# A change to a kernel

A Trainium2 kernel in raw Bass. Each change is traced through the code before it is run; then its result is given, and at the end why.

## The inputs

From the reference program:

~~~python
kernel_name = 'mk_hybrid_d1_jaxref_r4_5baa11'
~~~

The reference program's inputs, by name, type and shape:

~~~text
L0_attn_a_x: float32 [1, 4096, 256]
L0_attn_a_Wi: float32 [256, 256]
L0_attn_a_bi: float32 [256]
L0_attn_a_Wf: float32 [256, 256]
L0_attn_a_bf: float32 [256]
L0_attn_a_Wo: float32 [256, 256]
L0_attn_a_bo: float32 [256]
L0_attn_a_Ws: float32 [256, 256]
L0_attn_a_bs: float32 [256]
L0_attn_a_gamma: float32 [256]
L0_attn_a_beta: float32 [256]
L0_attn_b_Wq: float32 [256, 256]
L0_attn_b_bq: float32 [256]
L0_attn_b_Wk: float32 [256, 256]
L0_attn_b_bk: float32 [256]
L0_attn_b_Wv: float32 [256, 256]
L0_attn_b_bv: float32 [256]
L0_attn_b_Wo: float32 [256, 256]
L0_attn_b_bo: float32 [256]
L0_ffn_W_r: float32 [256, 256]
L0_ffn_W_k: float32 [256, 256]
L0_ffn_W_v: float32 [256, 256]
L0_ffn_mu_r: float32 [256]
L0_ffn_mu_k: float32 [256]
~~~

## The kernel

This version passes the check below. Parts that the changes do not touch are left out, as marked.

~~~python
from contextlib import ExitStack
import numpy as np
import concourse.bass as bass
# ... lines 4 to 9 stand in the diff
P = 128
TOKENS, DIM = 4096, 256
CHUNK = 512
CHUNKS = TOKENS // CHUNK
TT = CHUNK // P
CT = DIM // P
HEADS, HD = 16, 16
HG = 4
GROUPS = HEADS // HG
EPS = 1e-5
# ... lines 20 to 47 stand in the diff
    order = []
    for t in range(CHUNKS + 2):
# ... lines 50 to 53 left out
def attention_order():
    def pe_ns(n):
        return 3 + n / 2.4
    def act_ns(n):
        return 50 + n / 1.2
    def dve_ns(n):
        return 64 + n / 0.96
# ... lines 61 to 71 stand in the diff
    order = []
    pe = act = dve = 0.0
    slot_free, bank_free = [0.0, 0.0], [0.0, 0.0, 0.0]
    shift_at, placed_at, exp_at, copied_at = {}, {}, {}, {}
    jobs = scored = summed = made = 0
    made_work = 0
    shifted = outs = 0
    def job(cost):
        nonlocal pe, jobs
        pe = max(pe, slot_free[jobs % 2]) + cost
        jobs += 1
        return pe + SEEN
    while summed < len(tiles) or outs < len(STEPS):
        s_now = tiles[scored // HG][0] if scored < HG * len(tiles) else len(STEPS) - 1
        can = {}
# ... lines 87 to 92 left out
                can["scores"] = max(bank_free[scored % 3], placed_at[tiles[scored // HG][0]])
# ... lines 94 to 102 left out
        after = min(s + 1, len(STEPS) - 1)
# ... lines 104 to 107 left out
        kind = ready[0] if ready else min((k for k in rank if k in can), key=lambda k: can[k])
        if kind == "pv" and late and "max" in can and can["max"] <= pe + WORTH:
# ... lines 110 to 116 stand in the diff
            made_work += widths[made]
            made += 1
            if made in upto:
                dve += 1500
                shift_at[upto.index(made)] = dve
# ... lines 122 to 136 stand in the diff
            exp_at[scored // HG] = act + (MASKING if n < CHUNK or j == STEPS[s][1] * TT else 0)
            scored += 1
# ... lines 139 to 155 left out
def build(nc, x, Wi, bi, Wf, bf, Wo_gate, bo_gate, Ws, bs, gamma, beta, WqT, bq, WkT, bk, WvT, bv, WoT, bo,
          WrT, WkfT, WvfT, mu_r, mu_k, out):
    with ExitStack() as ctx:
        def sb(name, shape, dt=F32):
            return ctx.enter_context(nc.sbuf_tensor(name, shape, dt))
        def sem(name):
            return ctx.enter_context(nc.semaphore(name))
        weights = {n: sb("w_" + n, [P, CT, DIM]) for n in
                   ("f", "i", "s", "o", "r", "k", "v", "aq", "ak", "av", "ao")}
        gamma_b, beta_b, bv_b, bo_b = (sb(n, [P, DIM]) for n in ("gamma_b", "beta_b", "bv_b", "bo_b"))
        cols = sb("cols", [P, 10, CT])
        COL = {n: k for k, n in enumerate(("f", "i", "s", "o", "aq", "ak", "mu_r", "mu_k", "om_r", "om_k"))}
        ident = sb("ident", [P, P])
# ... lines 169 to 184 stand in the diff
        def blk(n, k=1):
            return arena[:, n * BLK:(n + k) * BLK]
        def tok(n):
            return blk(n).rearrange("p (t d) -> p t d", t=TT)
        def chan(n):
            return blk(n).rearrange("p (k t) -> p k t", k=CT)
# ... lines 191 to 194 left out
        a_h = [chan(n) for n in (10, 11)]
        a_x1 = [tok(n) for n in (12, 13)]
# ... lines 197 to 209 stand in the diff
        c_x = [tok(n) for n in (0, 1, 2, 3)]
        c_aT, c_xr, c_xk, c_k = (chan(n) for n in (4, 5, 6, 7))
# ... lines 212 to 215 left out
        def slot(n):
            return psum[:, n * SLOT:(n + 1) * SLOT]
        def slot_chan(n):
            return slot(n).rearrange("p (k t) -> p k t", k=CT)
        def slot_tok(n):
            return slot(n).rearrange("p (t d) -> p t d", t=TT)
# ... lines 222 to 229 stand in the diff
        consts_ready = sem("consts_ready")
        job_full = sem("job_full")
        z_ready, i_ready, rkv_ready = sem("z_ready"), sem("i_ready"), sem("rkv_ready")
        dve_step, pool_step = sem("dve_step"), sem("pool_step")
        stats_ready, rstd_ready = sem("stats_ready"), sem("rstd_ready")
        xn1_ready, x1T_ready = sem("xn1_ready"), sem("x1T_ready")
        f_ready, s_ready, o_ready = sem("f_ready"), sem("s_ready"), sem("o_ready")
        is_ready, h_ready, y_ready = sem("is_ready"), sem("h_ready"), sem("y_ready")
        x1_ready, xn2_ready, x2T_ready = sem("x1_ready"), sem("xn2_ready"), sem("x2T_ready")
        mix_ready, r_ready, relu_ready, k2_ready = (sem(n) for n in ("mix_ready", "r_ready", "relu_ready",
# ... lines 240 to 247 stand in the diff
        q_loaded = [sem(f"q_loaded{b}") for b in range(Q_RING)]
        m_full = sem("m_full")
        span_reduced, attn_ready = sem("span_reduced"), sem("attn_ready")
        scored, exp_done, masked, pv_done = sem("scored"), sem("exp_done"), sem("masked"), sem("pv_done")
        shift_ready, shift_placed = sem("shift_ready"), sem("shift_placed")
        o_copied = sem("o_copied")
        c_loaded = [sem(f"c_loaded{b}") for b in range(4)]
        aT_ready, xn4_ready, x4T_ready = sem("aT_ready"), sem("xn4_ready"), sem("x4T_ready")
        c_mix, c_r_ready, c_relu, c_k2 = sem("c_mix"), sem("c_r_ready"), sem("c_relu"), sem("c_k2")
        c_out, stored = sem("c_out"), sem("stored")
        c_stats, c_rstd = sem("c_stats"), sem("c_rstd")
        c_full = sem("c_full")
        c_rkv, c_x3 = sem("c_rkv"), sem("c_x3")
# ... lines 261 to 264 left out
        last_tile = []
        for g, c in STEPS:
# ... lines 267 to 272 stand in the diff
        def _(sp):
            def load_x(c):
                if c >= 3:
                    sp.wait_ge(x1_ready, c - 2)
                sp.dma_start(a_x[c % 3], rows(x, c)).then_inc(x_loaded[c % 3], 16)
            def vector(dst, v, s):
                sp.dma_start(cols[:, COL[dst], :], v.rearrange("(k p) -> p k", p=P),
# ... lines 280 to 302 stand in the diff
                vector(n, b, gates_loaded)
            load_x(1)
            load_x(2)
            for n, w in (("r", WrT), ("k", WkfT), ("v", WvfT), ("aq", WqT), ("ak", WkT), ("av", WvT), ("ao", WoT)):
# ... lines 307 to 346 stand in the diff
                if c >= 4:
                    sp.wait_ge(stored, 16 * (c - 3))
                sp.dma_start(c_x[c % 4], rows(x2_dram, c)).then_inc(c_loaded[c % 4], 16)
            sp.wait_ge(scored, HG * last_tile[-CHUNKS - 1])
# ... lines 351 to 359 left out
        def _(pool):
            steps = [0]
            def settle(ins):
                steps[0] += 1
                ins.then_inc(pool_step, 1)
                pool.wait_ge(pool_step, steps[0])
            lns = [0]
            def rstd_of(ready, done, first):
# ... lines 368 to 371 left out
                nc.gpsimd.tensor_tensor(rstd[:, n % 2, :], var_eps[:, n % 2, :], minus_half[:],
                                        ALU.pow).then_inc(done, 1)
# ... lines 374 to 376 left out
            def const(ins):
# ... lines 378 to 384 stand in the diff
            settle(nc.gpsimd.memset(mask_b[:], 0.0))
# ... lines 386 to 399 stand in the diff
                if 0 <= t - 2 < CHUNKS:
                    rstd_of(stats_ready, rstd_ready, 0)
                if t < CHUNKS:
                    pool.wait_ge(s_ready, t + 1)
                    nc.gpsimd.tensor_tensor(a_i[:], a_i[:], a_s[:], ALU.mult).then_inc(is_ready, 1)
# ... lines 405 to 415 stand in the diff
            leave(pool)
            for item in ORDER:
                if item[0] == "scores" and item[4] == HG - 1:
                    _, s, j, tile, _ = item
# ... lines 420 to 432 left out
        def _(act):
            def take(name, c):
                n = FIRST_N[name, c]
                act.wait_ge(job_full, n + 1)
                return n % 4
            for t in range(CHUNKS + 2):
# ... lines 439 to 477 left out
                if 0 <= b < CHUNKS:
# ... lines 479 to 481 left out
                    act.activation(a_x2T[(b + 1) % 2][:, :, 0:1], slot_chan(n)[:, :, CHUNK - 1:CHUNK], ACT.Copy)
# ... lines 483 to 502 stand in the diff
            for item in ORDER:
                if item[0] == "max":
                    jobs += 1
# ... lines 506 to 527 stand in the diff
                    act.wait_ge(pv_done, item[1] + 1)
                    act.activation(oT[:, s % 2], pv_bank, ACT.Copy).then_inc(o_copied, 1)
# ... lines 530 to 556 left out
        def _(dve):
            steps = [0]
            def settle(ins):
                steps[0] += 1
                ins.then_inc(dve_step, 1)
                dve.wait_ge(dve_step, steps[0])
# ... lines 563 to 577 left out
            def take(name, c):
                n = FIRST_N[name, c]
                dve.wait_ge(job_full, n + 1)
                return n % 4
# ... lines 582 to 593 left out
            def over_tokens(v):
# ... lines 595 to 607 stand in the diff
                        dve.wait_ge(x2_stored, 16 * (b - 1))
# ... lines 609 to 633 left out
                    ins.then_inc(h_ready, 1)
# ... lines 635 to 649 stand in the diff
                        bv_b[:].rearrange("p (a h d) -> p a h d", a=1, d=HD).to_broadcast([P, TT, HEADS, HD]),
                        ALU.add).then_inc(v_ready, 1)
                if t + 1 < CHUNKS:
                    dve.wait_ge(x_loaded[(t + 1) % 3], 16 * ((t + 1) // 3 + 1))
                    normalize(a_xn1[(t + 1) % 2], a_x[(t + 1) % 3], stats_ready, rstd_ready, 0)\
# ... lines 655 to 683 stand in the diff
                    s = item[1]
# ... lines 685 to 691 stand in the diff
                    nc.vector.tensor_tensor(
# ... lines 693 to 702 left out
            for t in range(CHUNKS + 2):
                a, b, c = t, t - 1, t - 2
# ... lines 705 to 711 stand in the diff
                    nc.vector.tensor_tensor(c_r, c_r, slot_tok(n), ALU.mult).then_inc(c_rkv, 1)
                    dve.wait_ge(c_rkv, c + 1)
                    nc.vector.tensor_tensor(c_x[c % 4], c_x[c % 4], c_r, ALU.add).then_inc(c_out, 1)
                if a < CHUNKS:
# ... lines 716 to 719 left out
                    nc.vector.tensor_tensor(x3, x3, slot_tok(n), ALU.add).then_inc(c_x3, 1)
                    dve.wait_ge(c_x3, a + 1)
                    normalize(c_xn4, x3, c_stats, c_rstd, first_lns).then_inc(xn4_ready, 1)
        @block.tensor
# ... lines 724 to 730 stand in the diff
                if m >= 4:
                    name, c = jobs[m - 4]
                    pe.wait_ge(read[name], {"q": 2 * c + 1, "kk": 2 * c + 2}.get(name, c + 1))
# ... lines 734 to 746 left out
            def tokens_out(n, w, src):
                for j in range(TT):
                    for k in range(CT):
# ... lines 750 to 756 stand in the diff
                    pe.wait_ge(y_ready, c + 1)
                    for j in range(TT):
                        for k in range(CT):
                            ins = nc.tensor.transpose(slot_tok(n)[:, j, k * P:(k + 1) * P],
                                                      a_o[:, k, j * P:(j + 1) * P], ident[:])
# ... lines 762 to 768 stand in the diff
                elif name == "x1T":
# ... lines 770 to 774 left out
                elif name in ("f", "i", "s", "o"):
                    if name == "f":
# ... lines 777 to 782 stand in the diff
                elif name == "x2T":
                    pe.wait_ge(xn2_ready, c + 1)
# ... lines 785 to 790 stand in the diff
                elif name == "v":
# ... lines 792 to 798 stand in the diff
            reads = []
            spans_sent = 0
            def claim_m(read, value):
                if len(reads) >= 2:
                    pe.wait_ge(*reads[-2])
                reads.append((read, value))
# ... lines 805 to 857 stand in the diff
                    s = next(k for k, e in enumerate(last_tile) if tile < e)
# ... lines 859 to 906 left out
def kernel(L0_attn_a_x, L0_attn_a_Wi, L0_attn_a_bi, L0_attn_a_Wf, L0_attn_a_bf, L0_attn_a_Wo, L0_attn_a_bo,
# ... lines 908 to 918 left out
    for name, a in zip(_INS, given):
        a = np.ascontiguousarray(a)
        arrays[f"in_{name}"] = a
        args.append(nc.dram_tensor(f"in_{name}", a.shape, mybir.dt.from_np(a.dtype), kind="ExternalInput").ap())
# ... lines 923 to 926 left out
~~~

## The check

Each version is built for the chip and then run in the instruction-level simulator with its race detector on. The run must end, and the outputs must be finite and agree with the reference within bounds. A version can fail by a data race, a semaphore race, a deadlock, NaN or inf, wrong values, a read of memory that it has not written, or a refusal by the build. The simulator fills memory that was never written with NaN and refuses most reads of bytes that still belong to an earlier tile.

## Change 1, to the kernel above

~~~diff
--- before.py
+++ after.py
@@ -4,6 +4,8 @@
 from concourse import mybir
 F32 = mybir.dt.float32
 BF16 = mybir.dt.bfloat16
+F16 = mybir.dt.float16
+I32 = mybir.dt.int32
 ALU = mybir.AluOpType
 ACT = mybir.ActivationFunctionType
 AX = mybir.AxisListType
@@ -20,28 +22,35 @@
 SCALE = HD ** -0.5
 MASKED = -1e30
 SLOT = CT * CHUNK
-Q_PARTS = (0, 0, 1, 0, 2, 1)
-K_PARTS = (0, 1, 0, 2, 0, 1)
+Q_PARTS = (0, 0, 1)
+K_PARTS = (0, 1, 0)
+PAIRS = HG // 2
+HALF = P // 2
 SCORE_ROWS = HD * len(Q_PARTS)
-MAX_ROWS = 3 * HG
+MAX_ROWS = 2
 STACK = SCORE_ROWS + MAX_ROWS
+QK_SCALE = 2.0 ** 8
+ROW_UNIT = 2.0 ** 15
+TOP = 2.0 ** 15
+EXPONENT = 0x7F800000
 VW = HD + 1
 SHIFT_AHEAD = 1
 SEEN, FREED = 230, 150
 MASKING = 900
+PLACING = 3500
 WORTH = 500
 RANK = ["scores", "pv", "max"]
 Q_RING = 4
-SPAN = 1024
-AHEAD = 8 * SPAN
+SPAN = 512
+AHEAD = 16 * SPAN
 STEPS = [(g, c if g % 2 == 0 else CHUNKS - 1 - c) for g in range(GROUPS) for c in range(CHUNKS)]
 def first_jobs():
     order = []
     for t in range(CHUNKS + 2):
         for name, c in (("yT", t - 1), ("r", t - 2), ("k", t - 2), ("x1T", t), ("kv", t - 2), ("f", t), ("i", t),
-                        ("s", t), ("o", t), ("x3T", t - 2), ("x2T", t - 1), ("q", t - 2), ("kk", t - 2),
+                        ("s", t), ("o", t), ("bound", t), ("x3T", t - 2), ("x2T", t - 1), ("q", t - 2), ("kk", t - 2),
                         ("v", t - 2)):
-            if 0 <= c < CHUNKS:
+            if 0 <= c < (1 if name == "bound" else CHUNKS):
                 order.append((name, c))
     return order
 def last_jobs():
@@ -61,11 +70,11 @@
     maxima = []
     for s, (g, c) in enumerate(STEPS):
         for qt in range(TT):
-            for h in range(HG):
+            for u in range(PAIRS):
                 keys = (c * TT + qt + 1) * P
                 for a in range(0, keys, SPAN):
-                    maxima.append((s, qt, h, a, min(a + SPAN, keys)))
-    widths = [m[4] - m[3] for m in maxima]
+                    maxima.append((s, qt, u, a, min(a + SPAN, keys)))
+    widths = [2 * (m[4] - m[3]) for m in maxima]
     upto = [sum(1 for m in maxima if m[0] <= s) for s in range(len(STEPS))]
     work = [sum(widths[:n]) for n in upto]
     tiles = [(s, j) for s, (g, c) in enumerate(STEPS) for j in range(TT * (c + 1))]
@@ -110,7 +119,7 @@
             kind = "scores" if "scores" in ready else "max"
         if kind == "max":
             m = maxima[made]
-            seen = job(pe_ns(widths[made]) + 60)
+            seen = job(pe_ns(widths[made] // 2) + 60)
             dve = max(dve, seen) + dve_ns(widths[made])
             slot_free[(jobs - 1) % 2] = dve + FREED
             order.append(("max", *m))
@@ -122,15 +131,15 @@
         elif kind == "shift":
             pe = max(pe, can["shift"])
             seen = job(240)
-            act = max(act, seen) + HG * act_ns(CHUNK)
+            act = max(act, seen) + act_ns(CHUNK)
             slot_free[(jobs - 1) % 2] = act + FREED
-            placed_at[shifted] = act + FREED
+            placed_at[shifted] = act + PLACING
             order.append(("shift", shifted))
             shifted += 1
         elif kind == "scores":
             s, j = tiles[scored // HG]
             n = CHUNK - max(0, j - STEPS[s][1] * TT) * P
-            pe = max(pe, can["scores"]) + pe_ns(n)
+            pe = max(pe, can["scores"]) + pe_ns(n) / 2
             order.append(("scores", s, j, scored // HG, scored % HG))
             act = max(act, pe + SEEN) + act_ns(n)
             bank_free[scored % 3] = act + FREED
@@ -169,16 +178,23 @@
         ident_b = sb("ident_b", [P, P], BF16)
         mask_b = sb("mask_b", [P, P], BF16)
         v_aug = sb("v_aug", [P, TOKENS // P, HEADS, VW])
-        q_stack = sb("q_stack", [P, Q_RING, HG, CHUNK], BF16)
-        head_rows = sb("head_rows", [P, HG, CHUNK], BF16)
+        q_stack = sb("q_stack", [P, Q_RING, PAIRS, CHUNK], F16)
+        unit_rows = sb("unit_rows", [MAX_ROWS, CHUNK], F16)
+        shift_rows = sb("shift_rows", [HG * MAX_ROWS, 2, CHUNK], F16)
+        ones = sb("ones", [P, P])
+        ident_h = sb("ident_h", [P, P], F16)
+        bound = sb("bound", [P, 4])
+        bound_pow = sb("bound_pow", [P, 4])
+        bound_exp = sb("bound_exp", [P, 4])
+        qk_scale = sb("qk_scale", [P, 2])
         stats = sb("stats", [P, TT, 6])
         mean_var = sb("mean_var", [P, 2, TT, 2])
         var_eps = sb("var_eps", [P, 2, TT])
         rstd = sb("rstd", [P, 2, TT])
         minus_half = sb("minus_half", [P, TT])
         span_max = sb("span_max", [P, 2, TT * HG, TOKENS // SPAN])
-        neg_max = sb("neg_max", [P, 3, TT * HG])
-        shift_parts = sb("shift_parts", [P, 2, TT * HG, 3], BF16)
+        neg_max = sb("neg_max", [P, TT * HG])
+        shift_parts = sb("shift_parts", [P, 2, TT * HG, MAX_ROWS], F16)
         inv_sum = sb("inv_sum", [P, 2, TT, HG])
         BLK = TT * DIM
         arena = sb("arena", [P, 31 * BLK + 8])
@@ -197,13 +213,13 @@
         a_xn2, a_xn3 = tok(14), tok(15)
         a_xr, a_xk, a_x3T, a_k = (chan(n) for n in (16, 17, 18, 19))
         a_r = tok(20)
-        a_qf, a_kf = chan(21), chan(22)
-        a_qp, a_kp = (arena[:, n * BLK:n * BLK + 3 * BLK // 2].bitcast(BF16).rearrange(
-            "p (r k t) -> p r k t", r=3, k=CT) for n in (23, 25))
+        w_squared = blk(21).rearrange("p (w k d) -> p w k d", w=2, k=CT)
+        bias_rows = arena[:, 22 * BLK:22 * BLK + 2 * DIM].rearrange("p (w d) -> p w d", w=2)
+        a_qp, a_kp = (blk(n).bitcast(F16).rearrange("p (r k t) -> p r k t", r=2, k=CT) for n in (23, 25))
         WT = CHUNK + 1
         a_x2T = [arena[:, 27 * BLK + b * CT * WT:27 * BLK + (b + 1) * CT * WT].rearrange(
             "p (k t) -> p k t", k=CT) for b in range(2)]
-        k_stack = blk(0, 16).bitcast(BF16).rearrange("p (b h t) -> p b h t", b=2, h=HG)
+        k_stack = blk(0, 8).bitcast(F16).rearrange("p (b u t) -> p b u t", b=2, u=PAIRS)
         probs = blk(16, 6).rearrange("p (b h t) -> p b h t", b=3, h=HG)
         oT = blk(22).rearrange("p (b t) -> p b t", b=2)
         attn = blk(23, 8).rearrange("p (t d) -> p t d", d=DIM)
@@ -222,8 +238,8 @@
         SCORE_RING = 3
         score_bank = [psum[:, 2 * SLOT + b * CHUNK:2 * SLOT + (b + 1) * CHUNK] for b in range(SCORE_RING)]
         pv_bank = psum[:, 2 * SLOT + 3 * CHUNK:4 * SLOT]
-        q_dram = nc.dram_tensor("q_parts", (3, DIM, TOKENS), BF16, kind="Internal").ap()
-        k_dram = nc.dram_tensor("k_parts", (3, DIM, TOKENS), BF16, kind="Internal").ap()
+        q_dram = nc.dram_tensor("q_parts", (2, DIM, TOKENS), F16, kind="Internal").ap()
+        k_dram = nc.dram_tensor("k_parts", (2, DIM, TOKENS), F16, kind="Internal").ap()
         x2_dram = nc.dram_tensor("x2_rows", (TOKENS, DIM), F32, kind="Internal").ap()
         gates_loaded, rest_loaded = sem("gates_loaded"), sem("rest_loaded")
         x_loaded = [sem(f"x_loaded{b}") for b in range(3)]
@@ -240,8 +256,10 @@
                                                                      "k2_ready"))
         x2_ready, x2_stored, xn3_ready, x3T_ready = (sem(n) for n in ("x2_ready", "x2_stored", "xn3_ready",
                                                                       "x3T_ready"))
-        part0_ready, rest1_ready, part1_ready, part2_ready = (sem(n) for n in (
-            "part0_ready", "rest1_ready", "part1_ready", "part2_ready"))
+        part0_ready, part1_ready = sem("part0_ready"), sem("part1_ready")
+        w_squared_ready, bound_ready, bound_raised = sem("w_squared_ready"), sem("bound_ready"), sem("bound_raised")
+        bound_read, qk_scaled, unit_placed = sem("bound_read"), sem("qk_scaled"), sem("unit_placed")
+        shift_copied = sem("shift_copied")
         parts_stored, v_ready = sem("parts_stored"), sem("v_ready")
         phase_a_done, pv_cleared = sem("phase_a_done"), sem("pv_cleared")
         k_loaded = [sem(f"k_loaded{b}") for b in range(4)]
@@ -267,6 +285,16 @@
             last_tile.append((last_tile[-1] if last_tile else 0) + TT * (c + 1))
         def leave(eng):
             eng.drain().then_inc(phase_a_done, 1)
+        def load_k(eng, g, b, c0, c1):
+            for half in range(2):
+                for i, r in enumerate(K_PARTS):
+                    ch = (g * HG + half * PAIRS) * HD
+                    src = k_dram[r, ch:ch + PAIRS * HD, c0 * CHUNK:c1 * CHUNK]
+                    row = HALF * half + HD * i
+                    eng.dma_start(k_stack[row:row + HD, g % 2, :, c0 * CHUNK:c1 * CHUNK],
+                                 src.rearrange("(u d) t -> d u t", d=HD)).then_inc(k_loaded[b], 16)
+        def head_of(i):
+            return (i % 2) * PAIRS + i // 2
         def rows(dram, c):
             return dram[c * CHUNK:(c + 1) * CHUNK, :].rearrange("(t p) d -> p t d", p=P)
         @block.sync
@@ -280,23 +308,34 @@
                              allow_slow_non_contiguous=True).then_inc(s, 16)
             def matrix(dst, w, s):
                 sp.dma_start(weights[dst][:], w.rearrange("(k p) e -> p k e", p=P)).then_inc(s, 16)
-            def load_k(g, b, c0, c1):
-                for i, r in enumerate(K_PARTS):
-                    src = k_dram[r, g * HG * HD:(g + 1) * HG * HD, c0 * CHUNK:c1 * CHUNK]
-                    sp.dma_start(k_stack[HD * i:HD * (i + 1), g % 2, :, c0 * CHUNK:c1 * CHUNK],
-                                 src.rearrange("(h d) t -> d h t", d=HD)).then_inc(k_loaded[b], 16)
-                if g < 2:
-                    for c in range(c0, c1):
-                        sp.dma_start(k_stack[SCORE_ROWS:STACK, g % 2, :, c * CHUNK:(c + 1) * CHUNK],
-                                     head_rows[SCORE_ROWS:STACK]).then_inc(k_loaded[b], 16)
+            def place_units():
+                for half in range(2):
+                    row = HALF * half + SCORE_ROWS
+                    for b in range(2):
+                        for u in range(PAIRS):
+                            sp.dma_start(
+                                k_stack[row:row + MAX_ROWS, b, u].rearrange("p (c t) -> p c t", t=CHUNK),
+                                unit_rows[:].rearrange("p (c t) -> p c t", c=1).to_broadcast(
+                                    [MAX_ROWS, CHUNKS, CHUNK])).then_inc(unit_placed, 16)
+            def place_shift(s):
+                sp.wait_ge(shift_copied, s + 1)
+                for half in range(2):
+                    row = HALF * half + SCORE_ROWS
+                    for u in range(PAIRS):
+                        i = u * 2 + half
+                        sp.dma_start(q_stack[row:row + MAX_ROWS, s % Q_RING, u],
+                                     shift_rows[MAX_ROWS * i:MAX_ROWS * (i + 1), s % 2]).then_inc(shift_placed, 16)
             def load_q(s):
                 g, c = STEPS[s]
                 if s >= Q_RING:
                     sp.wait_ge(scored, HG * last_tile[s - Q_RING])
-                for i, r in enumerate(Q_PARTS):
-                    src = q_dram[r, g * HG * HD:(g + 1) * HG * HD, c * CHUNK:(c + 1) * CHUNK]
-                    sp.dma_start(q_stack[HD * i:HD * (i + 1), s % Q_RING],
-                                 src.rearrange("(h d) t -> d h t", d=HD)).then_inc(q_loaded[s % Q_RING], 16)
+                for half in range(2):
+                    for i, r in enumerate(Q_PARTS):
+                        ch = (g * HG + half * PAIRS) * HD
+                        src = q_dram[r, ch:ch + PAIRS * HD, c * CHUNK:(c + 1) * CHUNK]
+                        row = HALF * half + HD * i
+                        sp.dma_start(q_stack[row:row + HD, s % Q_RING],
+                                     src.rearrange("(u d) t -> d u t", d=HD)).then_inc(q_loaded[s % Q_RING], 16)
             load_x(0)
             for n, w, b in (("f", Wf, bf), ("i", Wi, bi), ("s", Ws, bs), ("o", Wo_gate, bo_gate)):
                 matrix(n, w, gates_loaded)
@@ -307,40 +346,42 @@
                 matrix(n, w, rest_loaded)
             for n, v in (("aq", bq), ("ak", bk), ("mu_r", mu_r), ("mu_k", mu_k)):
                 vector(n, v, rest_loaded)
-            for dst, v in ((gamma_b, gamma), (beta_b, beta), (bv_b, bv), (bo_b, bo)):
-                sp.dma_start(dst[:], v.partition_broadcast(P)).then_inc(rest_loaded, 16)
+            for dst, v in ((gamma_b[:], gamma), (beta_b[:], beta), (bv_b[:], bv), (bo_b[:], bo),
+                           (bias_rows[:, 0], bq), (bias_rows[:, 1], bk)):
+                sp.dma_start(dst, v.partition_broadcast(P)).then_inc(rest_loaded, 16)
             for t in range(2, CHUNKS + 2):
                 c = t - 2
                 if t + 1 < CHUNKS:
                     load_x(t + 1)
                 if c == CHUNKS - 1:
                     sp.wait_ge(x1_ready, CHUNKS)
-                    sp.wait_ge(parts_stored, 6 * 16 * c)
-                    load_k(0, 0, 0, 1)
+                    sp.wait_ge(parts_stored, 4 * 16 * c)
+                    load_k(sp, 0, 0, 0, 1)
                     load_q(0)
                     load_q(1)
-                    load_k(0, 3, 1, CHUNKS - 1)
+                    load_k(sp, 0, 3, 1, CHUNKS - 1)
                     load_q(2)
+                    sp.wait_ge(consts_ready, 5)
+                    place_units()
                 sp.wait_ge(x2_ready, c + 1)
                 sp.dma_start(rows(x2_dram, c), a_x1[c % 2]).then_inc(x2_stored, 16)
-                sp.wait_ge(part2_ready, 2 * (c + 1))
+                sp.wait_ge(part1_ready, 2 * (c + 1))
                 for dram, parts in ((q_dram, a_qp), (k_dram, a_kp)):
-                    for r in range(3):
+                    for r in range(2):
                         sp.dma_start(dram[r, :, c * CHUNK:(c + 1) * CHUNK].rearrange("(k p) t -> p k t", p=P),
                                      parts[:, r]).then_inc(parts_stored, 16)
             leave(sp)
-            sp.wait_ge(parts_stored, 6 * 16 * CHUNKS)
+            sp.wait_ge(parts_stored, 4 * 16 * CHUNKS)
             sp.wait_ge(x2_stored, 16 * CHUNKS)
-            load_k(0, 1, CHUNKS - 1, CHUNKS)
+            load_k(sp, 0, 1, CHUNKS - 1, CHUNKS)
             for s in range(3, Q_RING):
                 load_q(s)
+            sp.wait_ge(phase_a_done, 5)
+            load_k(sp, 1, 2, 0, CHUNKS)
+            place_shift(0)
             for s in range(len(STEPS)):
-                if s % CHUNKS == 0 and s // CHUNKS + 1 < GROUPS:
-                    if s:
-                        sp.wait_ge(scored, HG * last_tile[s - 1])
-                    else:
-                        sp.wait_ge(phase_a_done, 5)
-                    load_k(s // CHUNKS + 1, 2 if s == 0 else (s // CHUNKS + 1) % 2, 0, CHUNKS)
+                if s + 1 < len(STEPS):
+                    place_shift(s + 1)
                 if s + Q_RING < len(STEPS):
                     load_q(s + Q_RING)
             def load_c(c):
@@ -378,7 +419,7 @@
                 ready[0] += 1
                 ins.then_inc(consts_ready, 1)
                 pool.wait_ge(consts_ready, ready[0])
-            for m in (ident, ident_b):
+            for m in (ident, ident_b, ident_h):
                 settle(nc.gpsimd.memset(m[:], 0.0))
                 const(nc.gpsimd.affine_select(out=m[:], in_=m[:], compare_op=ALU.not_equal, fill=1.0, base=0,
                                               pattern=[[-1, P]], channel_multiplier=1))
@@ -386,14 +427,15 @@
             const(nc.gpsimd.affine_select(out=mask_b[:], in_=mask_b[:], compare_op=ALU.is_ge, fill=MASKED, base=0,
                                           pattern=[[-1, P]], channel_multiplier=1))
             settle(nc.gpsimd.memset(a_x2T[0][:, :, 0:1], 0.0))
-            hr = head_rows[SCORE_ROWS:STACK]
-            settle(nc.gpsimd.memset(hr, 1.0))
-            settle(nc.gpsimd.affine_select(out=hr, in_=hr, compare_op=ALU.is_ge, fill=0.0, base=0,
-                                           pattern=[[-3, HG], [0, CHUNK]], channel_multiplier=1))
-            const(nc.gpsimd.affine_select(out=hr, in_=hr, compare_op=ALU.is_ge, fill=0.0, base=2,
-                                          pattern=[[3, HG], [0, CHUNK]], channel_multiplier=-1))
+            settle(nc.gpsimd.memset(ones[:], 1.0))
+            for col, e in enumerate((-0.25, 0.25, -0.5, -0.5)):
+                settle(nc.gpsimd.memset(bound_exp[:, col:col + 1], e))
+            const(nc.gpsimd.memset(unit_rows[:], ROW_UNIT))
             const(nc.gpsimd.memset(v_aug[:], 1.0))
             for t in range(CHUNKS + 2):
+                if t == 1:
+                    pool.wait_ge(bound_ready, 1)
+                    nc.gpsimd.tensor_tensor(bound_pow[:], bound[:], bound_exp[:], ALU.pow).then_inc(bound_raised, 1)
                 if 0 <= t - 1 < CHUNKS:
                     rstd_of(stats_ready, rstd_ready, 0)
                     rstd_of(stats_ready, rstd_ready, 0)
@@ -405,11 +447,6 @@
                     pool.wait_ge(h_ready, t + 1)
                     pool.wait_ge(o_ready, t + 1)
                     nc.gpsimd.tensor_tensor(a_o[:], a_o[:], a_h[t % 2], ALU.mult).then_inc(y_ready, 1)
-                if 0 <= t - 2 < CHUNKS:
-                    for n, (rest, parts) in enumerate(((a_qf, a_qp), (a_kf, a_kp))):
-                        pool.wait_ge(part1_ready, 2 * (t - 2) + n + 1)
-                        nc.gpsimd.tensor_tensor(parts[:, 2], rest, parts[:, 1],
-                                                ALU.subtract).then_inc(part2_ready, 1)
                 if t + 1 < CHUNKS:
                     rstd_of(stats_ready, rstd_ready, 0)
             first_lns = lns[0]
@@ -483,20 +520,15 @@
                     act.activation(a_x2T[b % 2][:, :, 1:], slot_chan(n), ACT.Copy).then_inc(x2T_ready, 1)
                 if 0 <= c < CHUNKS:
                     if c == 0:
-                        act.wait_ge(rest_loaded, 16 * 15)
+                        act.wait_ge(qk_scaled, 1)
                     else:
-                        act.wait_ge(parts_stored, 6 * 16 * c)
-                    for m, (name, bias, full, parts) in enumerate((("q", "aq", a_qf, a_qp),
-                                                                   ("kk", "ak", a_kf, a_kp))):
+                        act.wait_ge(parts_stored, 4 * 16 * c)
+                    for name, bias, parts in (("q", "aq", a_qp), ("kk", "ak", a_kp)):
                         n = take(name, c)
                         for k in range(CT):
-                            bias_k = cols[:, COL[bias], k:k + 1]
-                            act.activation(full[:, k], slot_chan(n)[:, k], ACT.Identity, bias=bias_k)
-                            ins = act.activation(parts[:, 0, k], slot_chan(n)[:, k], ACT.Identity, bias=bias_k)
+                            ins = act.activation(parts[:, 0, k], slot_chan(n)[:, k], ACT.Identity,
+                                                 bias=cols[:, COL[bias], k:k + 1])
                         ins.then_inc(part0_ready, 1)
-                    for m, (full, parts) in enumerate(((a_qf, a_qp), (a_kf, a_kp))):
-                        act.wait_ge(rest1_ready, 2 * c + m + 1)
-                        act.activation(parts[:, 1], full, ACT.Copy).then_inc(part1_ready, 1)
             leave(act)
             jobs = 0
             tiles = 0
@@ -506,22 +538,24 @@
                 elif item[0] == "shift":
                     s = item[1]
                     act.wait_ge(m_full, jobs + 1)
-                    src = slot(jobs % 2)[SCORE_ROWS:STACK, 0:CHUNK]
-                    for h in range(HG):
-                        ins = act.activation(q_stack[SCORE_ROWS:STACK, s % Q_RING, h], src, ACT.Copy)
-                    ins.then_inc(shift_placed, 1)
+                    if s >= 2:
+                        act.wait_ge(shift_placed, 16 * HG * (s - 1))
+                    act.activation(shift_rows[:, s % 2], slot(jobs % 2)[0:HG * MAX_ROWS, 0:CHUNK],
+                                   ACT.Copy).then_inc(shift_copied, 1)
                     jobs += 1
                 elif item[0] == "scores":
-                    _, s, j, tile, h = item
+                    _, s, j, tile, i = item
                     g, c = STEPS[s]
                     q0 = max(0, j - c * TT) * P
                     if tiles == 0:
                         act.wait_ge(phase_a_done, 5)
                     act.wait_ge(scored, tiles + 1)
-                    if h == 0 and tile >= 3:
+                    if c == (0 if g % 2 == 0 else CHUNKS - 1) and j == 0 and i == 0 and 1 <= g < GROUPS - 1:
+                        load_k(act, g + 1, (g + 1) % 2, 0, CHUNKS)
+                    if i == 0 and tile >= 3:
                         act.wait_ge(pv_done, tile - 2)
-                    act.activation(probs[:, tile % 3, h, q0:], score_bank[tiles % SCORE_RING][:, q0:],
-                                   ACT.Exp, scale=SCALE).then_inc(exp_done, 1)
+                    act.activation(probs[:, tile % 3, head_of(i), q0:], score_bank[tiles % SCORE_RING][:, q0:],
+                                   ACT.Exp, scale=SCALE / QK_SCALE).then_inc(exp_done, 1)
                     tiles += 1
                 elif item[0] == "pv" and item[1] + 1 in last_tile:
                     s = last_tile.index(item[1] + 1)
@@ -595,13 +629,45 @@
                 return v[:].rearrange("p (a d) -> p a d", a=1).to_broadcast([P, TT, DIM])
             dve.wait_ge(x_loaded[0], 16)
             normalize(a_xn1[0], a_x[0], stats_ready, rstd_ready, 0).then_inc(xn1_ready, 1)
-            dve.wait_ge(rest_loaded, 16 * 15)
+            dve.wait_ge(rest_loaded, 16 * 17)
+            for n, name in enumerate(("aq", "ak")):
+                w = weights[name]
+                ins = nc.vector.tensor_tensor(w_squared[:, n], w[:], w[:], ALU.mult)
+            ins.then_inc(w_squared_ready, 1)
             for src, dst in (("mu_r", "om_r"), ("mu_k", "om_k")):
                 ins = nc.vector.tensor_scalar(cols[:, COL[dst], :], cols[:, COL[src], :], -1.0, 1.0,
                                               ALU.mult, ALU.add)
             settle(ins)
+            def scale_q_and_k():
+                n = take("bound", 0)
+                settle(nc.vector.tensor_tensor(bias_rows, bias_rows, bias_rows, ALU.mult))
+                sums = slot(n).rearrange("p (w d) -> p w d", w=2)[:, :, 0:DIM]
+                ins = nc.vector.scalar_tensor_tensor(out=bias_rows, in0=sums, scalar=float(DIM), in1=bias_rows,
+                                                     op0=ALU.mult, op1=ALU.add)
+                ins.then_inc(bound_read, 1)
+                dve.wait_ge(bound_read, 1)
+                settle(nc.vector.tensor_reduce(bound[:, 0:2], bias_rows, AX.X, ALU.max))
+                settle(nc.vector.tensor_scalar(bound[:, 0:2], bound[:, 0:2], 2.0, 1e-30, ALU.mult, ALU.max))
+                nc.vector.tensor_copy(bound[:, 2:4], bound[:, 0:2]).then_inc(bound_ready, 1)
+                dve.wait_ge(bound_raised, 1)
+                sq, sk = qk_scale[:, 0:1], qk_scale[:, 1:2]
+                settle(nc.vector.tensor_tensor(sq, bound_pow[:, 0:1], bound_pow[:, 1:2], ALU.mult))
+                settle(nc.vector.tensor_scalar(sq, sq, QK_SCALE ** 0.5, None, ALU.mult))
+                settle(nc.vector.tensor_scalar(bound_pow[:, 2:4], bound_pow[:, 2:4], TOP, None, ALU.mult))
+                settle(nc.vector.tensor_tensor(sq, sq, bound_pow[:, 2:3], ALU.min))
+                settle(nc.vector.tensor_scalar(sq.bitcast(I32), sq.bitcast(I32), EXPONENT, None, ALU.bitwise_and))
+                settle(nc.vector.reciprocal(sk, sq))
+                settle(nc.vector.tensor_scalar(sk, sk, 1.25 * QK_SCALE, None, ALU.mult))
+                settle(nc.vector.tensor_tensor(sk, sk, bound_pow[:, 3:4], ALU.min))
+                settle(nc.vector.tensor_scalar(sk.bitcast(I32), sk.bitcast(I32), EXPONENT, None, ALU.bitwise_and))
+                for name, by in (("aq", sq), ("ak", sk)):
+                    nc.vector.tensor_scalar(weights[name][:], weights[name][:], by, None, ALU.mult)
+                    ins = nc.vector.tensor_scalar(cols[:, COL[name], :], cols[:, COL[name], :], by, None, ALU.mult)
+                ins.then_inc(qk_scaled, 1)
             for t in range(CHUNKS + 2):
                 a, b, c = t, t - 1, t - 2
+                if t == 1:
+                    scale_q_and_k()
                 if 0 <= b < CHUNKS:
                     n = take("yT", b)
                     if b >= 2:
@@ -635,15 +701,20 @@
                 if 0 <= b < CHUNKS:
                     dve.wait_ge(x2T_ready, b + 1)
                     if b == 0:
-                        dve.wait_ge(consts_ready, 5)
+                        dve.wait_ge(consts_ready, 6)
                     mix(a_x2T[b % 2], a_xr, a_xk, mix_ready)
                 if 0 <= c < CHUNKS:
-                    for m, (full, parts) in enumerate(((a_qf, a_qp), (a_kf, a_kp))):
+                    for m, (name, bias, parts) in enumerate((("q", "aq", a_qp), ("kk", "ak", a_kp))):
+                        n = take(name, c)
                         dve.wait_ge(part0_ready, 2 * c + m + 1)
-                        nc.vector.tensor_tensor(full, full, parts[:, 0], ALU.subtract).then_inc(rest1_ready, 1)
+                        for k in range(CT):
+                            ins = nc.vector.scalar_tensor_tensor(
+                                out=parts[:, 1, k], in0=slot_chan(n)[:, k], scalar=cols[:, COL[bias], k:k + 1],
+                                in1=parts[:, 0, k], op0=ALU.add, op1=ALU.subtract)
+                        ins.then_inc(part1_ready, 1)
                     n = take("v", c)
                     if c == 0:
-                        dve.wait_ge(consts_ready, 5)
+                        dve.wait_ge(consts_ready, 6)
                     nc.vector.tensor_tensor(
                         v_aug[:, c * TT:(c + 1) * TT, :, 0:HD],
                         slot_tok(n).rearrange("p t (h d) -> p t h d", d=HD),
@@ -655,29 +726,29 @@
                         .then_inc(xn1_ready, 1)
             first_lns = lns[0]
             leave(dve)
-            dve.wait_ge(part0_ready, 2 * CHUNKS)
+            dve.wait_ge(part1_ready, 2 * CHUNKS)
             nc.vector.memset(pv_bank, 0.0).then_inc(pv_cleared, 1)
             jobs = reduced = 0
             for item in ORDER:
                 if item[0] == "max":
-                    _, s, qt, h, k0, k1 = item
+                    _, s, qt, u, k0, k1 = item
                     dve.wait_ge(m_full, jobs + 1)
-                    nc.vector.tensor_reduce(span_max[:, s % 2, qt * HG + h, k0 // SPAN:k0 // SPAN + 1],
-                                            slot(jobs % 2)[:, 0:k1 - k0], AX.X, ALU.max)\
+                    row = qt * HG + u * 2
+                    nc.vector.tensor_reduce(span_max[:, s % 2, row:row + 2, k0 // SPAN],
+                                            slot_chan(jobs % 2)[:, :, 0:k1 - k0], AX.X, ALU.max)\
                         .then_inc(span_reduced, 1)
                     jobs += 1
                     reduced += 1
-                    if qt == TT - 1 and h == HG - 1 and k1 == (STEPS[s][1] + 1) * CHUNK:
+                    if qt == TT - 1 and u == PAIRS - 1 and k1 == (STEPS[s][1] + 1) * CHUNK:
                         dve.wait_ge(span_reduced, reduced)
                         spans = (k1 + SPAN - 1) // SPAN
                         nm, parts = neg_max, shift_parts[:, s % 2]
-                        settle(nc.vector.tensor_reduce(nm[:, 0], span_max[:, s % 2, :, 0:spans], AX.X, ALU.max,
+                        settle(nc.vector.tensor_reduce(nm[:], span_max[:, s % 2, :, 0:spans], AX.X, ALU.max,
                                                        negate=True))
-                        settle(nc.vector.tensor_copy(parts[:, :, 0], nm[:, 0]))
-                        settle(nc.vector.tensor_tensor(nm[:, 1], nm[:, 0], parts[:, :, 0], ALU.subtract))
-                        settle(nc.vector.tensor_copy(parts[:, :, 1], nm[:, 1]))
-                        settle(nc.vector.tensor_tensor(nm[:, 2], nm[:, 1], parts[:, :, 1], ALU.subtract))
-                        nc.vector.tensor_copy(parts[:, :, 2], nm[:, 2]).then_inc(shift_ready, 1)
+                        settle(nc.vector.tensor_scalar(parts[:, :, 0], nm[:], 1.0 / ROW_UNIT, None, ALU.mult))
+                        nc.vector.scalar_tensor_tensor(out=parts[:, :, 1], in0=nm[:], scalar=1.0 / ROW_UNIT,
+                                                       in1=parts[:, :, 0], op0=ALU.mult, op1=ALU.subtract)\
+                            .then_inc(shift_ready, 1)
                 elif item[0] == "shift":
                     jobs += 1
                 elif item[0] == "out":
@@ -685,7 +756,7 @@
                     g, c = STEPS[s]
                     if s == 0:
                         dve.wait_ge(phase_a_done, 5)
-                        dve.wait_ge(parts_stored, 6 * 16 * CHUNKS)
+                        dve.wait_ge(parts_stored, 4 * 16 * CHUNKS)
                     dve.wait_ge(m_full, jobs + 1)
                     o = slot(jobs % 2)[:, 0:CHUNK].rearrange("p (t h d) -> p t h d", t=TT, h=HG)
                     settle(nc.vector.reciprocal(inv_sum[:, s % 2], o[:, :, :, HD]))
@@ -705,7 +776,7 @@
                 if 0 <= b < CHUNKS:
                     dve.wait_ge(x4T_ready, b + 1)
                     if b == 0:
-                        dve.wait_ge(consts_ready, 6)
+                        dve.wait_ge(consts_ready, 7)
                     mix(c_x4T[b % 2], c_xr, c_xk, c_mix)
                 if 0 <= c < CHUNKS:
                     n = c_take("kv", c)
@@ -724,7 +795,7 @@
         def _(pe):
             FIRST_READ = {"yT": z_ready, "r": r_ready, "k": relu_ready, "x1T": x1T_ready, "kv": rkv_ready,
                           "f": f_ready, "i": i_ready, "s": s_ready, "o": o_ready, "x3T": x3T_ready,
-                          "x2T": x2T_ready, "q": part0_ready, "kk": part0_ready, "v": v_ready}
+                          "x2T": x2T_ready, "q": part1_ready, "kk": part1_ready, "v": v_ready, "bound": bound_read}
             LAST_READ = {"x4T": x4T_ready, "aT": aT_ready, "kv": c_rkv, "proj": c_x3, "r": c_r_ready,
                          "k": c_relu}
             def claim(m, jobs, read):
@@ -750,7 +821,7 @@
                         ins = nc.tensor.matmul(slot_tok(n)[:, j], src[:, k, j * P:(j + 1) * P], w[:, k],
                                                start=(k == 0), stop=(k == CT - 1))
                 return ins
-            pe.wait_ge(consts_ready, 3)
+            pe.wait_ge(consts_ready, 4)
             for m, (name, c) in enumerate(FIRST):
                 n = claim(m, FIRST, FIRST_READ)
                 if name == "yT":
@@ -762,7 +833,7 @@
                 elif name == "r":
                     pe.wait_ge(mix_ready, c + 1)
                     if c == 0:
-                        pe.wait_ge(rest_loaded, 16 * 15)
+                        pe.wait_ge(rest_loaded, 16 * 17)
                     ins = tokens_out(n, weights["r"], a_xr)
                 elif name == "k":
                     ins = channels_out(n, weights["k"], a_xk)
@@ -777,6 +848,13 @@
                         pe.wait_ge(x1T_ready, c + 1)
                         pe.wait_ge(gates_loaded, 16 * 8)
                     ins = channels_out(n, weights[name], a_x1T)
+                elif name == "bound":
+                    pe.wait_ge(consts_ready, 5)
+                    pe.wait_ge(w_squared_ready, 1)
+                    for w in range(2):
+                        for k in range(CT):
+                            ins = nc.tensor.matmul(slot(n)[:, w * CHUNK:w * CHUNK + DIM], ones[:], w_squared[:, w, k],
+                                                   start=(k == 0), stop=(k == CT - 1))
                 elif name == "x3T":
                     pe.wait_ge(xn3_ready, c + 1)
                     ins = to_channels(n, a_xn3)
@@ -785,6 +863,8 @@
                     ins = to_channels(n, a_xn2)
                 elif name == "q":
                     pe.wait_ge(x3T_ready, c + 1)
+                    if c == 0:
+                        pe.wait_ge(qk_scaled, 1)
                     ins = channels_out(n, weights["aq"], a_x3T)
                 elif name == "kk":
                     ins = channels_out(n, weights["ak"], a_x3T)
@@ -792,7 +872,7 @@
                     ins = tokens_out(n, weights["av"], a_x3T)
                 ins.then_inc(job_full, 1)
             leave(pe)
-            pe.wait_ge(part0_ready, 2 * CHUNKS)
+            pe.wait_ge(part1_ready, 2 * CHUNKS)
             pe.wait_ge(v_ready, CHUNKS)
             scores = 0
             q_seen, k_seen = -1, -1
@@ -805,53 +885,58 @@
                 return (len(reads) - 1) % 2
             for item in ORDER:
                 if item[0] == "max":
-                    _, s, qt, h, k0, k1 = item
+                    _, s, qt, u, k0, k1 = item
                     g, c = STEPS[s]
                     spans_sent += 1
                     n = claim_m(span_reduced, spans_sent)
                     if s != q_seen:
                         q_seen = s
-                        pe.wait_ge(q_loaded[s % Q_RING], 16 * len(Q_PARTS) * (s // Q_RING + 1))
+                        pe.wait_ge(q_loaded[s % Q_RING], 16 * 2 * len(Q_PARTS) * (s // Q_RING + 1))
                     if (g, c) != k_seen:
                         k_seen = (g, c)
                         if g == 0:
-                            b, chunks = {0: (0, 1), CHUNKS - 1: (1, 1)}.get(c, (3, CHUNKS - 2))
-                            pe.wait_ge(k_loaded[b], 16 * len(K_PARTS) + 16 * chunks)
+                            b = {0: 0, CHUNKS - 1: 1}.get(c, 3)
+                            pe.wait_ge(k_loaded[b], 16 * 2 * len(K_PARTS))
                         elif g == 1:
-                            pe.wait_ge(k_loaded[2], 16 * len(K_PARTS) + 16 * CHUNKS)
+                            pe.wait_ge(k_loaded[2], 16 * 2 * len(K_PARTS))
                         else:
-                            pe.wait_ge(k_loaded[g % 2], 16 * len(K_PARTS) * 2 + 16)
-                    for a in range(k0, k1, CHUNK):
-                        b = min(a + CHUNK, k1)
-                        ends = b == (c * TT + qt + 1) * P
-                        ins = nc.tensor.matmul(slot(n)[:, a - k0:b - k0],
-                                               q_stack[0:SCORE_ROWS, s % Q_RING, h, qt * P:(qt + 1) * P],
-                                               k_stack[0:SCORE_ROWS, g % 2, h, a:b], start=True, stop=not ends)
-                        if ends:
-                            ins = nc.tensor.matmul(slot(n)[:, b - P - k0:b - k0], ident_b[:], mask_b[:],
+                            pe.wait_ge(k_loaded[g % 2], 16 * 2 * len(K_PARTS) * 2)
+                    ends = k1 == (c * TT + qt + 1) * P
+                    for half in range(2):
+                        row = HALF * half
+                        ins = nc.tensor.matmul(slot_chan(n)[:, half, 0:k1 - k0],
+                                               q_stack[row:row + SCORE_ROWS, s % Q_RING, u, qt * P:(qt + 1) * P],
+                                               k_stack[row:row + SCORE_ROWS, g % 2, u, k0:k1],
+                                               start=True, stop=not ends)
+                    if ends:
+                        for half in range(2):
+                            ins = nc.tensor.matmul(slot_chan(n)[:, half, k1 - P - k0:k1 - k0], ident_b[:], mask_b[:],
                                                    start=False, stop=True)
                     ins.then_inc(m_full, 1)
                 elif item[0] == "shift":
                     s = item[1]
-                    n = claim_m(shift_placed, s + 1)
+                    n = claim_m(shift_copied, s + 1)
                     pe.wait_ge(shift_ready, s + 1)
                     for qt in range(TT):
                         ins = nc.tensor.matmul(
-                            slot(n)[SCORE_ROWS:STACK, qt * P:(qt + 1) * P],
+                            slot(n)[0:HG * MAX_ROWS, qt * P:(qt + 1) * P],
                             shift_parts[:, s % 2, qt * HG:(qt + 1) * HG, :].rearrange("p h r -> p (h r)"),
-                            ident_b[:], start=True, stop=True)
+                            ident_h[:], start=True, stop=True)
                     ins.then_inc(m_full, 1)
                 elif item[0] == "scores":
-                    _, s, j, tile, h = item
+                    _, s, j, tile, i = item
                     g, c = STEPS[s]
                     q0 = max(0, j - c * TT) * P
-                    if j == 0 and h == 0:
-                        pe.wait_ge(shift_placed, s + 1)
+                    row, u = HALF * (i % 2), i // 2
+                    if j == 0 and i == 0:
+                        pe.wait_ge(shift_placed, 16 * HG * (s + 1))
+                        if s == 0:
+                            pe.wait_ge(unit_placed, 16 * 4 * PAIRS)
                     if scores >= SCORE_RING:
                         pe.wait_ge(exp_done, scores - SCORE_RING + 1)
                     nc.tensor.matmul(score_bank[scores % SCORE_RING][:, q0:],
-                                     k_stack[0:STACK, g % 2, h, j * P:(j + 1) * P],
-                                     q_stack[0:STACK, s % Q_RING, h, q0:], start=True, stop=True).then_inc(scored, 1)
+                                     k_stack[row:row + STACK, g % 2, u, j * P:(j + 1) * P],
+                                     q_stack[row:row + STACK, s % Q_RING, u, q0:], start=True, stop=True).then_inc(scored, 1)
                     scores += 1
                 elif item[0] == "pv":
                     tile = item[1]
~~~

### Trace

**Step 1. The hunks.**
1. Dtypes `F16`, `I32`.
2. Constants: three stacked parts instead of six, `PAIRS`=2, `HALF`=64, `MAX_ROWS`=2, `STACK`=50, `SPAN`=512; job "bound".
3. `attention_order`: maxima per pair, `PLACING`.
4. `q_stack` (F16), `unit_rows`, `shift_rows`, `ones`, `bound*`, `qk_scale`, `neg_max`, `shift_parts`.
5. Arena: `w_squared` block 21, `bias_rows` 22, `a_qp`/`a_kp` blocks 23/25, `k_stack` blocks 0-7.
6. DRAM parts, new semaphores, `load_k(eng, ...)`, `head_of`.
7. SP: `place_units`, `place_shift`, `load_q`, counts.
8. Pool: constants, `pow`, the part-2 subtraction removed.
9. ACT: one part per q/k, shift copy, `load_k` for groups 2 and 3.
10. DVE: squares, `scale_q_and_k`, second part, paired reduce, split of the shift.
11. PE: bound job, paired max, shift, half-array scores.

**Step 2. Constant counts.** The `const` order is ident 1, ident_b 2, ident_h 3, mask_b 4, unit_rows 5, v_aug 6. PE waits 4, the bound job and SP wait 5, and DVE waits 6 for `v_aug`; the later constant moves from 6 to 7. `ones` is settled before constant 5. The counts agree. `rest_loaded`: 7 matrices + 4 vectors + 6 broadcasts = 17, as in `16 * 17`. ACT's old wait for 15 is replaced by `qk_scaled`, which DVE raises after its own wait for 17.

**Step 3. Does the bound job deadlock?** Jobs at t=0 are x1T, f, i, s, o, bound (m=5); then yT is 6, x1T 7, f 8, i 9. At m=9 `claim` waits `bound_read` ≥ 1. DVE at t=1 takes bound (`job_full` ≥ 6), which PE issues after `w_squared_ready`, raised before the DVE loop. DVE then waits `bound_raised`; Pool waits `bound_ready` as the first act of its t=1, and its t=0 tail needs only t=0 work. No cycle. PE's q at c=0 (t=2) and ACT both wait `qk_scaled`.

**Step 4. Bound arithmetic and operands.** The matmul writes 256 fp32 at offset 0 and at 512: one bank each. `sums` is the only PSUM input of its instruction. `bias_rows` is squared under `settle`, then rewritten elementwise. `bound` columns 0-1 are settled and 2-3 copied before Pool reads all four; `bound_exp` columns are all written. `sq` becomes a power of two 2^a by the exponent mask; 1.25·256/2^a masked gives 2^(8-a), so the product is exactly 256, matching `SCALE / QK_SCALE`, unless a `TOP` clamp bites, which needs norms far outside ordinary ones. Could the integer mask fail? The Trainium skill states that bitwise AND is exact on the raw lane and that an immediate is a raw pattern there. How the builder encodes the Python integer is not printed; some risk remains.

**Step 5. q and k parts.** ACT writes part 0 in fp16; DVE waits `part0_ready` ≥ 2c+m+1 and writes (psum + bias) − part 0 to part 1. PE's slot claim now uses `part1_ready` (2c+1, 2c+2), so the slot lives until DVE is done. ACT may read kk's slot while DVE reads q's: different slots, so different banks. Overwriting part 1 is ordered through ACT's `parts_stored` ≥ 64c; four DMAs make 64 per chunk. The products 0·0, 0·1, 1·0 match both tuples.

**Step 6. k_stack aliasing.** 2·2·4096 fp16 is 32 KiB, blocks 0-7. `place_units` writes both b while phase A ends. Is b=1 (blocks 4-7) still owned? The old b=0 load already reached into blocks 0-7 after the same `x1_ready` wait, so no new blocks are touched. In the last phase `c_x` fills blocks 0-3 after group 2's scores: that is b=0, while group 3 uses b=1, blocks 4-7. `c_aT` to `c_k` occupy 4-7; their data depend on PE jobs issued after the attention matmuls, and PE completes matmuls in program order per the Trainium skill.

**Step 7. Loads.** Six DMAs per `load_k` give 96, as PE waits; groups 2 and 3 reuse semaphores 0 and 1 and wait 192. ACT issues group g+1 after `scored` of the first tile of g, so group g-1's readers of that half are finished. PE's max of g+1 lies about one group later, so its wait is not ahead of the issuing score. Its `k_dram` source is ordered through `k_loaded[2]`, which SP issued after 512 on `parts_stored`. `q_loaded`: 6 DMAs, 96 per ring use, matching.

**Step 8. Max.** Each pair writes half 0 and half 1 of a slot, two banks, from row tiles at 0 and 64 with 48 rows; no bank is shared. The masks then accumulate in each bank. For chunk c every qt has c+1 spans of 512, so `span_max[..., 0:spans]` is fully written: c=0 one span, c=3 four, c=7 eight. The reduce takes [P,2,w] to [P,2] at rows qt·4+2u.

**Step 9. Head order.** Row u·2+half in `span_max`, shift row 2i+r, `place_shift` i = u·2+half, scores i with half i%2 and u=i//2, and `head_of(i)` = 2·half+u equal to the loaded channel. All agree. Scores read rows 0-49 or 64-113: 48 loaded, two placed, with waits `unit_placed` ≥ 128 (8 DMAs) and `shift_placed` ≥ 64(s+1). Neighbouring scores use different banks.

**Step 10. Is `shift_placed` a semaphore race?** Four DMAs per step share one semaphore. Step s+1's placement follows shift s+1 on PE. If that shift comes after scores (s, j=0), PE has already waited for step s's full count. Could shift s+1 come first? It would need all maxima of s+1 made before scoring s begins. Steps cost 16·(512c+320): 5120 for c=0, 13312 for c=1. The smallest consecutive pair, 15 and 16, needs 10240, above `AHEAD` = 8192. At the start, step 1's maxima take over 13 µs of modelled DVE time against `PLACING` 3500 ns. The lines applying `AHEAD` are left out, so this is not fully closed.

**Step 11. Shift buffers.** ACT overwrites `shift_rows[s % 2]` after 64(s-1), that is, placements 0 to s-2. SP's `load_q(s)`, issued before `place_shift(s)`, waits for scores of s-4, freeing the ring rows. SP's wait on `shift_copied` before `load_q(s+4)` needs shift s+1, which the order gives well before maxima of s+4.

**Step 12. Weighing.** Space falls: `head_rows` is gone and `q_stack` halves. No fault follows from the printed lines. The riskiest new access is the placement of shift rows on one shared semaphore, closed by `pe.wait_ge(shift_placed, 16 * HG * (s + 1))` given the order; the integer mask is second. The forecast is a pass.

Verdict before the run: it passes the check (chance of passing: 73 in 100).

### Result

The version failed with a semaphore race.

~~~text
SemaphoreRace: SP (I-383) increments semaphore 162:shift_placed from 960 to 976 and is not ordered after PE (I-17259)'s wait for it >= 960, which can be met by SP (I-371) (incremented it to 912), SP (I-372) (incremented it to 928), SP (I-373) (incremented it to 944), SP (I-374) (incremented it to 960) and also by SP (I-372) (incremented it to 928), SP (I-373) (incremented it to 944), SP (I-374) (incremented it to 960) and this update: on hardware the wait may pass after either.
~~~

## Trying a fix

Each `place_shift` adds 64 to `shift_placed`. PE I-17259's wait for 960 is therefore that of the scores of step 14; SP I-371 to I-374 raise 896 to 960 for that step, and I-383 is the first placement of step 15. Step 10 tests a pair of steps, but shift 15 needs only step 15's own maxima: 4·128·(1+2+3+4) = 5120, below `AHEAD` = 8192. Shift 15 likely precedes step 14's first scores, so `shift_copied` can release I-383 before PE waits, and step 14's four DMAs may still be unfinished. The change set this off by replacing ACT copies with DMAs on one semaphore. ACT's wait for `16 * HG * (s - 1)` at shift 16 has the same gap. Placement s must follow the full count 64·s; waiting in `place_shift` serves both readers.

~~~diff
--- before.py
+++ after.py
@@ -320,4 +320,6 @@
             def place_shift(s):
                 sp.wait_ge(shift_copied, s + 1)
+                if s:
+                    sp.wait_ge(shift_placed, 16 * HG * s)
                 for half in range(2):
                     row = HALF * half + SCORE_ROWS
~~~

Every increment beyond 64·s is now ordered after all increments that make up 64·s, whatever order the shifts and scores take, so the PE and ACT waits cannot be met by a later step. SP waits only for DMAs it has already issued, so no deadlock cycle arises, and no count or buffer changes. What remains is a fault hidden behind step 15, such as the last phase's reuse of blocks 4 to 7, or numerical bounds. Chance of passing: 86 in 100.

The patched version passed the check.

The run confirms that holding each placement behind the full count of the earlier ones removes the report; the patched version was not run on a chip. The patch cures the fault. It gives up overlap between the DMAs of successive placements, and SP's following `load_q` also waits. That `AHEAD` let shift 15 go first rests on left-out lines. The run did not test ACT's wait separately, but the same added line covers it.

## Why change 1 failed

The rule that decides the case: an increment that a wait did not count is safe when it is ordered after the wait, or after the increments that the wait counted. Here neither held. The Trainium skill's DMA page gives the hardware side: with DMAs in flight on one semaphore, a later one's increments can fill the count before an earlier one has landed. A chip could score with stale shift rows, so it is harmed too (not run).

Before the change, ACT wrote the rows itself, with one `then_inc(shift_placed, 1)` per step from an in-order engine.

The trace in hindsight. Step 10 named the right semaphore and asked the right question, then let it go. Its pair sum assumed that the limit counts from the step being scored. The lines applying it are not printed, while the printed `after = min(s + 1, len(STEPS) - 1)` and `SHIFT_AHEAD = 1` point to a shift running one step ahead.

A schedule estimate did not settle it: in the failing version `place_shift(s + 1)` is held behind step s's DMAs only if PE's program order puts shift s+1 after PE's wait for step s, and no other printed wait holds it there. The patched version adds such a wait in SP. Step 12 then called the access "closed by" the very wait that the increments can meet early, although step 10 had said "not fully closed".

Step 11 accepted ACT's `64(s-1)` as proof that placements 0 to s-2 had landed. With step s-1 possibly in flight on the same semaphore, it is not.

To carry over. When batches of DMAs count on one semaphore, as after a write by an in-order engine becomes DMAs, check for each wait that the next batch's increments are ordered after that wait, or after the increments that it counts. A modelled schedule does not replace that order.
